# A change to a kernel

A Trainium2 kernel in raw Bass. Each change is traced through the code before it is run; then its result is given, and at the end why.

## The inputs

From the reference program:

~~~python
kernel_name = 'mk_adj_preln_d2_adj_512_576a16'
~~~

The reference program's inputs, by name, type and shape:

~~~text
x: float32 [4096, 512]
adj: float32 [4096, 4096]
L0_gnn_Wq: float32 [512, 512]
L0_gnn_bq: float32 [512]
L0_gnn_Wk: float32 [512, 512]
L0_gnn_bk: float32 [512]
L0_gnn_Wv: float32 [512, 512]
L0_gnn_bv: float32 [512]
L1_gnn_weight: float32 [512, 512]
L1_gnn_linear_i: float32 [1, 8, 64]
L1_gnn_linear_j: float32 [1, 8, 64]
~~~

## The kernel

This version passes the check below. Parts that the changes do not touch are left out, as marked.

~~~python
from contextlib import ExitStack
import concourse.bass as bass
from concourse import mybir
N, D, P = 4096, 512, 128
H, F = 8, 64
C = D // P
NT = N // P
BW = 512
NB = N // BW
Q = 4
NG = NT // Q
LAG = 2
SLOTS = 4
EPS = 1e-5
ALPHA = 0.2
BIG = 1e10
HALF = 0.5 / float(D) ** 0.5
G_UP = 1024.0
W_UP = 256.0
V_UP = 16.0
P_UP = 32768.0
class Count:
    def __init__(self, sem):
        self.sem, self.base, self.n = sem, 0, 0
    def inc(self, instruction, by=1):
        instruction.then_inc(self.sem, by)
        self.n += by
    def now(self):
        return self.base + self.n if self.n else self.base
    def enter(self, k, per):
        self.start, self.per = self.n, per
        self.base, self.n = k * per + self.start, 0
    def leave(self, times):
        assert self.n == self.per, (self.n, self.per)
        self.base, self.n = 0, self.start + times * self.per
class Tile:
    def __init__(self, k, off):
        self.t, self.par, self.n = 2 * k + off, off % 2, k + off // 2
def build(nc, x, adj, wq, bq, wk, bk, wv, bv, w1, lin_i, lin_j, out):
    f32, f16 = mybir.dt.float32, mybir.dt.float16
    i32, u32 = mybir.dt.int32, mybir.dt.uint32
    ALU, ACT, AX = mybir.AluOpType, mybir.ActivationFunctionType, mybir.AxisListType
    RMAX = bass.bass_isa.ReduceOp.max
    ds = bass.ds
    tt_dram = nc.dram_tensor("tt_scratch", (NT, P, 2 * C * P), f16, kind="Internal").ap()
    aijt_dram = nc.dram_tensor("aijt_scratch", (2 * H, N), f32, kind="Internal").ap()
    wh_dram = nc.dram_tensor("wh_scratch", (N, D), f32, kind="Internal").ap()
    with ExitStack() as ctx:
        def sb(name, shape, dt):
            return ctx.enter_context(nc.sbuf_tensor(name, shape, dt))
        def sem(name):
            return ctx.enter_context(nc.semaphore(name))
        ht = sb("ht", [P, 2, C, N], f16)
        v = sb("v", [P, 2, NT, D], f16)
        rows = sb("rows", [P, 2, N], f32)
# ... lines 56 to 62 left out
        whs = sb("whs", [P, D], f32)
        bvb = sb("bvb", [P, D], f32)
        h1s = sb("h1s", [P, 2, D], f16)
        h1t = sb("h1t", [P, 2, C, P], f16)
        ident = sb("ident", [P, P], f32)
        aij = sb("aij", [P, NT, 2 * H], f32)
        r_all = sb("r_all", [P, NT], f32)
        cm = sb("cm", [P, NB, 8], f32)
        ci = sb("ci", [P, NB, 8], u32)
        block_base = sb("block_base", [P, NB], f32)
        cidx = sb("cidx", [P, NB], f32)
        ceq = sb("ceq", [P, NB], f32)
        top = sb("top", [P, 8], f32)
        off2 = sb("off2", [P, 2], f32)
        idxf = sb("idxf", [P, 1], f32)
        idx_all = sb("idx_all", [P, NT], u32)
        gap_all = sb("gap_all", [P, NT], f32)
        bmax = sb("bmax", [P, NB], f32)
        rmax = sb("rmax", [P, 1], f32)
        shift = sb("shift", [P, 2], f32)
        sums = sb("sums", [P, 2, NB], f32)
# ... lines 84 to 105 left out
        split = gmat[:, :, :, :].rearrange("p a c n -> p (a c n)").rearrange("p (s a n) -> p s a n", s=SLOTS, a=2)
        pre = rows[:, :, :].rearrange("p a b -> p (a b)")
# ... lines 108 to 111 left out
        ttmp = [x1[:, :], y]
        bq_row, bk_row = x1[:, :], y
        w2b = whs
        rtmp = h1t[:, :, :, :].rearrange("p a c n -> p (a c n)").bitcast(f32)
        gath = ht[:, :, :, :].rearrange("p a c n -> p (a c n)").bitcast(f32)\
            .rearrange("p (t n) -> p t n", n=D)
        wh_all = vraw.rearrange("p (t n) -> p t n", n=D)
        bank = [ctx.enter_context(nc.psum_tensor(f"bank{i}", [P, BW], f32)) for i in range(8)]
        qk_ps, av_ps, wh_ps, aij_ps = bank[0:4], bank[4], bank[6], bank[7]
        wt_ps, g_ps, fold_ps, v_ps, t_ps = bank[2:8], bank[2:6], bank[6], bank[0:4], bank[4:8]
        big = ht[:, :, :, :].rearrange("p a c n -> p (a c n)").bitcast(f32)
        ajb = [big[:, 0:N], big[:, N:2 * N]]
        terms = [rows[:, 1], big[:, 2 * N:3 * N]]
        offs = rows[:, 0]
        ptf = work[:, :].bitcast(f32)[:, 0:2 * BW].rearrange("p (s n) -> p s n", s=2)
        aijt = big[:, 3 * N:3 * N + BW]
        x_rows = x.rearrange("(t p) d -> t p d", p=P)
        x_groups = x.rearrange("(g q p) d -> g p q d", q=Q, p=P)
        adj_rows = adj.rearrange("(t p) n -> t p n", p=P)
        wh_rows = wh_dram.rearrange("(t p) d -> t p d", p=P)
# ... lines 132 to 149 left out
        qk_done, s_done, shift_ok, exp_done = sem("qk_done"), sem("s_done"), sem("shift_ok"), sem("exp_done")
        p_hi, p_lo, av_done = sem("p_hi"), sem("p_lo"), sem("av_done")
        pt_in = [sem(f"pt{s}_in") for s in range(SLOTS)]
        xb_ok, x1_ok, x1_out = sem("xb_ok"), sem("x1_ok"), sem("x1_out")
        x1_stats, rstd1_ok, h1_ok = sem("x1_stats"), sem("rstd1_ok"), sem("h1_ok")
        h1_hi, h1_lo, h1t_in, wh_mm, wh_ok, wh_out, aij_ok = (
            sem("h1_hi"), sem("h1_lo"), sem("h1t_in"), sem("wh_mm"), sem("wh_ok"), sem("wh_out"), sem("aij_ok"))
        dve_step, pool_step = sem("dve_step"), sem("pool_step")
        dve_stood, pool_stood, sp_stood = sem("dve_stood"), sem("pool_stood"), sem("sp_stood")
        red_ok, redall_ok, flag_ok = sem("red_ok"), sem("redall_ok"), sem("flag_ok")
        gath_in = [sem(f"gath{g}_in") for g in range(NG)]
        out_out = sem("out_out")
        ajt_mm, ajt_ok, ajt_out = sem("ajt_mm"), sem("ajt_ok"), sem("ajt_out")
        gen_wh_in, gen_adj_in, gen_x1_in, gen_off = sem("gen_wh_in"), sem("gen_adj_in"), sem("gen_x1_in"), sem("gen_off")
        gen_aj_in = [sem("gen_aj0_in"), sem("gen_aj1_in")]
        gen_sum, gen_term, gen_shift, gen_exp = sem("gen_sum"), sem("gen_term"), sem("gen_shift"), sem("gen_exp")
        gen_tr, gen_pt, gen_av, gen_y, gen_out = sem("gen_tr"), sem("gen_pt"), sem("gen_av"), sem("gen_y"), sem("gen_out")
        gen_step = sem("gen_step")
        block = ctx.enter_context(nc.Block())
        def general(eng):
            eng.wait_ge(flag_ok, 1)
            return eng.value_load(flag[0:1, 0:1], min_val=0, max_val=1) > 0
        LOOPS = NT // 2 - 1
        def main_phase(eng, step, counts=(), per=()):
            step(Tile(0, 0), None, None)
            step(Tile(0, 1), Tile(0, 0), None)
            step(Tile(0, 2), Tile(0, 1), Tile(0, 0))
            step(Tile(0, 3), Tile(0, 2), Tile(0, 1))
            with eng.Fori(1, LOOPS) as k:
                for c, n in zip(counts, per):
                    c.enter(k - 1, n)
                step(Tile(k, 2), Tile(k, 1), Tile(k, 0))
                step(Tile(k, 3), Tile(k, 2), Tile(k, 1))
            for c, n in zip(counts, per):
                c.leave(LOOPS - 1)
            step(None, Tile(0, NT - 1), Tile(0, NT - 2))
            step(None, None, Tile(0, NT - 1))
        @block.sync
        def _(sp):
            def load_w(m, w):
                sp.dma_start(wraw[:, m], w.rearrange("(c p) n -> p c n", p=P)).then_inc(w_in[m], 16)
            def load_xg(g, par):
                sp.dma_start(xg[:, par], x_groups[g]).then_inc(xg_in[par], 16)
            def load_tb(t):
                sp.dma_start(tb[:, t].rearrange("p a c n -> p (a c n)"), tt_dram[t]).then_inc(tb_in[t], 16)
            def load_row(t):
                for g in range(NB):
                    sp.dma_start(rows[:, t, g * BW:(g + 1) * BW], adj_rows[t][:, g * BW:(g + 1) * BW])\
                        .then_inc(adj_in[t][g], 16)
                sp.dma_start(xt[:, t], x_rows[t]).then_inc(x_in[t], 16)
# ... lines 200 to 204 left out
            for b, row in ((bq, bq_row), (bk, bk_row)):
                sp.dma_start(row, b.partition_broadcast(P)).then_inc(b_rows_in, 16)
            load_w(2, wv)
            load_xg(1, 1)
            load_w(3, w1)
            for n, lin in enumerate((lin_i, lin_j)):
                sp.dma_start(linb[:, n], lin.rearrange("a h f -> (a h f)").partition_broadcast(P)).then_inc(lin_in, 16)
            sp.dma_start(bvb[:, :], bv.partition_broadcast(P)).then_inc(bv_in, 16)
            def transpose_h(g):
                for q in range(Q):
                    sp.wait_ge(h_lo, Q * g + q + 1)
                    sp.sem_inc(sp_stood, 1)
                    sp.dma_start_transpose(
                        ht[:, :, :, ds((Q * g + q) * P, P)].rearrange("p a c n -> p (a c) n"),
                        hs[:, q].rearrange("p a n -> p (a n)")).then_inc(ht_in[q], 16)
            def reload_xg(g, par):
                sp.wait_ge(xg_used, Q * (g - 1))
                load_xg(g, par)
# ... lines 223 to 249 left out
            def transpose(ta, g):
                sp.wait_ge(p_lo, NB * ta.t + g + 1)
                sp.sem_inc(sp_stood, 1)
                if not (isinstance(ta.t, int) and ta.t == 0 and g < SLOTS):
                    sp.wait_ge(av_done, NB * ta.t + g + 1 - SLOTS)
                    sp.sem_inc(sp_stood, 1)
                sp.dma_start_transpose(pt[:, g % SLOTS].rearrange("p a (b n) -> p (a b) n", n=P),
                                       split[:, g % SLOTS].rearrange("p a n -> p (a n)"))\
                    .then_inc(pt_in[g % SLOTS], 16)
            def transpose_h1(tl):
                sp.wait_ge(h1_lo, tl.t + 1)
                sp.sem_inc(sp_stood, 1)
                if not (isinstance(tl.t, int) and tl.t == 0):
                    sp.wait_ge(wh_mm, tl.t)
                    sp.sem_inc(sp_stood, 1)
                sp.dma_start_transpose(h1t[:, :, :, :].rearrange("p a c n -> p (a c) n"),
                                       h1s[:, :, :].rearrange("p a n -> p (a n)")).then_inc(h1t_in, 16)
            def step(tq, ta, tl, last=False):
                more = tq is not None and not last
                for g in range(NB):
                    if ta is not None:
                        transpose(ta, g)
                    if ta is not None and more:
                        sp.dma_start(rows[:, ta.par, g * BW:(g + 1) * BW],
                                     adj_rows[ta.t + 2][:, g * BW:(g + 1) * BW]).then_inc(adj_in[ta.par][g], 16)
                    if tl is not None and g == 1:
                        sp.wait_ge(x1_ok, tl.t + 1)
                        sp.dma_start(out_rows[tl.t], x1[:, :]).then_inc(x1_out, 16)
                    if tl is not None and g == 3:
                        transpose_h1(tl)
                        if tq is not None:
                            sp.dma_start(xt[:, tl.par], x_rows[tl.t + 2]).then_inc(x_in[tl.par], 16)
                    if tl is not None and g == 6:
                        sp.wait_ge(wh_ok, tl.t + 1)
                        sp.dma_start(wh_rows[tl.t], whs[:, :]).then_inc(wh_out, 16)
                if more:
                    sp.wait_ge(qk_done, NB * (tq.t + 1))
                    sp.dma_start(tb[:, tq.par].rearrange("p a c n -> p (a c n)"), tt_dram[tq.t + 2])\
                        .then_inc(tb_in[tq.par], 16)
            step(Tile(0, 0), None, None)
            step(Tile(0, 1), Tile(0, 0), None)
# ... lines 291 to 296 left out
            for g in range(NB):
                transpose(ta, g)
                sp.dma_start(rows[:, ta.par, g * BW:(g + 1) * BW],
                             adj_rows[ta.t + 2][:, g * BW:(g + 1) * BW]).then_inc(adj_in[ta.par][g], 16)
                if g == 1:
                    sp.wait_ge(x1_ok, tl.t + 1)
# ... lines 303 to 306 left out
                if g == 6:
                    sp.wait_ge(wh_ok, tl.t + 1)
                    sp.dma_start(wh_rows[tl.t], whs[:, :]).then_inc(wh_out, 16)
            step(Tile(0, NT - 1), Tile(0, NT - 2), Tile(0, NT - 3), last=True)
            step(None, Tile(0, NT - 1), Tile(0, NT - 2))
            step(None, None, Tile(0, NT - 1))
            sp.wait_ge(x1_out, 16 * NT)
            sp.wait_ge(wh_out, 16 * NT)
            with sp.If(general(sp)):
                for b in range(C):
                    sp.wait_ge(ajt_ok, b + 1)
                    for n in range(NG):
                        t = NG * b + n
                        sp.dma_start(aijt_dram[:, t * P:(t + 1) * P],
                                     aijt[n * 2 * H:(n + 1) * 2 * H, b * P:(b + 1) * P]).then_inc(ajt_out, 16)
                sp.wait_ge(ajt_out, 16 * NT)
                sp.wait_ge(av_done, NB * NT)
                sp.dma_start(wh_all, wh_rows.rearrange("t p n -> p t n")).then_inc(gen_wh_in, 16)
                sp.wait_ge(p_lo, NB * NT)
                with sp.Fori(0, NT) as t:
                    sp.dma_start(offs, adj_rows[ds(t, 1)].rearrange("t p n -> p (t n)")).then_inc(gen_adj_in, 16)
                    sp.dma_start(x1[:, :], out_rows[ds(t, 1)].rearrange("t p n -> p (t n)")).then_inc(gen_x1_in, 16)
                    for h in range(H):
                        if h >= 2:
                            sp.wait_ge(gen_sum, H * t + h - 1)
                        sp.dma_start(ajb[h % 2], aijt_dram[H + h:H + h + 1, :].rearrange("a n -> (a n)")
                                     .partition_broadcast(P)).then_inc(gen_aj_in[h % 2], 16)
                    sp.wait_ge(gen_y, H * t + H)
                    sp.dma_start(out_rows[ds(t, 1)].rearrange("t p n -> p (t n)"), y).then_inc(gen_out, 16)
                sp.wait_ge(gen_out, 16 * NT)
            with sp.Else():
                sp.wait_ge(out_out, 16 * NG)
        @block.gpsimd
        def _(pool):
            step_n = Count(pool_step)
            def settle():
                pool.wait_ge(pool_step, step_n.now())
            pool.memset(ident[:, :], 0.0).then_inc(ident_0, 1)
            pool.memset(mhalf[:, :], -0.5)
            pool.iota(block_base[:, :], pattern=[[BW, NB]], base=0, channel_multiplier=0,
                      allow_small_or_imprecise_dtypes=True).then_inc(consts_ok, 1)
            pool.wait_ge(ident_0, 1)
            pool.affine_select(out=ident[:, :], in_=ident[:, :], compare_op=ALU.not_equal, fill=1.0,
                               base=0, pattern=[[-1, P]], channel_multiplier=1).then_inc(ident_ok, 1)
            pool.wait_ge(consts_ok, 1)
            def rsqrt(n, stats_sem, value, done):
                pool.wait_ge(stats_sem, value)
                pool.sem_inc(pool_stood, 1)
                step_n.inc(nc.gpsimd.tensor_scalar(rstd[:, 0:n], mv[:, 0:n, 1], EPS, None, op0=ALU.add))
                settle()
                nc.gpsimd.tensor_tensor(rstd[:, 0:n], rstd[:, 0:n], mhalf[:, 0:n], ALU.pow).then_inc(done, 1)
            def t_low(g):
                for c in range(C):
                    pool.wait_ge(t_hi, 4 * g + c + 1)
                    nc.gpsimd.tensor_tensor(
                        tst[:, :, 1, c, :], ttmp[c % 2].rearrange("p (q n) -> p q n", q=Q),
                        tst[:, :, 0, c, :], ALU.subtract).then_inc(t_lo, 1)
            rsqrt(Q, x_stats, 1, rstd_ok)
            pool.wait_ge(w_in[3], 16)
# ... lines 366 to 380 left out
            t_low(NG - 1)
            def step(tq, ta, tl):
                if ta is None and tl is None:
                    pool.wait_ge(bv_in, 16)
                if ta is not None:
                    pool.wait_ge(x_in[ta.par], 16 * (ta.n + 1))
                    nc.gpsimd.tensor_tensor(xt[:, ta.par], xt[:, ta.par], bvb[:, :], ALU.add).then_inc(xb_ok, 1)
                if tl is not None:
                    rsqrt(1, x1_stats, tl.t + 1, rstd1_ok)
            main_phase(pool, step, (step_n,), (2,))
            pool.wait_ge(red_ok, 1)
            nc.gpsimd.partition_all_reduce(redall[:, :], red[:, :], P, RMAX).then_inc(redall_ok, 1)
            pool.wait_ge(wh_out, 16 * NT)
            with pool.If(general(pool)):
                pool.wait_ge(gen_out, 16 * NT)
            with pool.Else():
                pool.wait_ge(qk_done, NB * NT)
                pool.wait_ge(x1_out, 16 * NT)
                def add_rows(g):
                    pool.wait_ge(gath_in[g], 16 * Q)
                    pool.dma_start(out_rows[g * Q:(g + 1) * Q].rearrange("t p n -> p t n"), gath[:, g * Q:(g + 1) * Q],
                                   accum_op=ALU.add).then_inc(out_out, 16)
                for t in range(NT):
                    pool.indirect_dma_start(out=gath[:, t], out_offset=None, in_=wh_dram[:, :],
                                            in_offset=bass.IndirectOffsetOnAxis(idx_all[:, t:t + 1], 0))\
                        .then_inc(gath_in[t // Q], 16)
                    if t % Q == Q - 1 and t // Q >= 1:
                        add_rows(t // Q - 1)
                add_rows(NG - 1)
        @block.scalar
        def _(act):
            for n in range(C + C // 2):
                act.wait_ge(wt_mm, n + 1)
                nc.scalar.activation(wt[:, n // C, n % C], wt_ps[n % 6][:, :], ACT.Copy).then_inc(wt_act, 1)
            def h_high(g, par, q):
                act.wait_ge(h_ok, Q * g + q + 1)
                if not (isinstance(g, int) and g == 0):
                    act.wait_ge(ht_in[q], 16 * g)
                nc.scalar.activation(hs[:, q, 0], xg[:, par, q], ACT.Relu).then_inc(h_hi, 1)
            def g_high(c):
                act.wait_ge(g_mm, c + 1)
                nc.scalar.activation(gmat[:, 0, c], g_ps[c][:, :], ACT.Copy, scale=HALF * G_UP).then_inc(g_hi, 1)
            def w_high(m, dst, done):
                act.wait_ge(w_in[m], 16)
                nc.scalar.activation(dst[:, 0], wraw[:, m], ACT.Copy, scale=W_UP).then_inc(done, 1)
            def group(g, par, more=True):
                for q in range(Q):
# ... lines 428 to 458 left out
            def exps(ta, g):
                nc.scalar.activation(rows[:, ta.par, g * BW:(g + 1) * BW], rows[:, ta.par, g * BW:(g + 1) * BW],
                                     ACT.Exp, scale=2.0, bias=shift[:, ta.par:ta.par + 1],
                                     accum_out=sums[:, ta.par, g:g + 1]).then_inc(exp_done, 1)
            def step(tq, ta, tl):
                if ta is not None:
                    act.wait_ge(shift_ok, ta.t + 1)
                    exps(ta, 0)
                for g in range(NB):
                    if ta is not None:
                        if g + 1 < NB:
                            exps(ta, g + 1)
                        act.wait_ge(exp_done, NB * ta.t + g + 1)
                        if not (isinstance(ta.t, int) and ta.t == 0 and g < SLOTS):
                            act.wait_ge(pt_in[g % SLOTS], 16 * (NB // SLOTS * ta.t + g // SLOTS))
                        nc.scalar.activation(split[:, g % SLOTS, 0], rows[:, ta.par, g * BW:(g + 1) * BW],
                                             ACT.Copy, scale=P_UP)\
                            .then_inc(p_hi, 1)
                    if tl is not None and g == 2:
                        act.wait_ge(h1_ok, tl.t + 1)
                        act.wait_ge(h1t_in, 16 * tl.t)
                        nc.scalar.activation(h1s[:, 0], xt[:, tl.par], ACT.Relu).then_inc(h1_hi, 1)
                    if tl is not None and g == 5:
                        act.wait_ge(wh_mm, tl.t + 1)
                        act.wait_ge(wh_out, 16 * tl.t)
                        nc.scalar.activation(whs[:, :], wh_ps[:, :], ACT.Copy, scale=1.0 / W_UP).then_inc(wh_ok, 1)
            main_phase(act, step)
            with act.If(general(act)):
                def add(t, h):
                    act.wait_ge(gen_aj_in[h % 2], 16 * (H // 2 * t + h // 2 + 1))
                    if h >= 2:
                        act.wait_ge(gen_tr, NB * (H * t + h - 1))
                    nc.scalar.activation(terms[h % 2], ajb[h % 2], ACT.Identity,
                                         bias=aij[:, ds(t, 1), h:h + 1].rearrange("p a b -> p (a b)")).then_inc(gen_sum, 1)
                with act.Fori(0, NT) as t:
                    add(t, 0)
                    for h in range(H):
                        if h + 1 < H:
                            add(t, h + 1)
                        act.wait_ge(gen_shift, H * t + h + 1)
                        nc.scalar.activation(terms[h % 2], terms[h % 2], ACT.Exp, bias=shift[:, h % 2:h % 2 + 1],
                                             accum_out=sums[:, h % 2, 0:1]).then_inc(gen_exp, 1)
# ... lines 501 to 507 left out
        def _(dve):
            chain = Count(dve_step)
            def link(ins):
                chain.inc(ins)
            def settle():
                dve.wait_ge(dve_step, chain.now())
            def alone():
                dve.sem_inc(dve_stood, 1)
# ... lines 516 to 525 left out
            def ln_apply(g, par, q):
                if q == 0:
                    dve.wait_ge(rstd_ok, g + 1)
                nc.vector.tensor_scalar(xg[:, par, q], xg[:, par, q], mv[:, q, 0:1], rstd[:, q:q + 1],
                                        op0=ALU.subtract, op1=ALU.mult).then_inc(h_ok, 1)
            def h_low(g, par, q):
                dve.wait_ge(h_hi, Q * g + q + 1)
                nc.vector.scalar_tensor_tensor(hs[:, q, 1], xg[:, par, q], 0.0, hs[:, q, 0],
                                               ALU.max, ALU.subtract).then_inc(h_lo, 1)
            def r_of(g, par, q):
                if not (isinstance(g, int) and g == 0 and q == 0):
                    dve.wait_ge(xg_used, Q * g + q)
                nc.vector.scalar_tensor_tensor(rtmp, xg[:, par, q], 0.0, w2b[:, :], ALU.max, ALU.mult,
                                               accum_out=r_all[:, ds(Q * g + q, 1)]).then_inc(xg_used, 1)
            def v_low(g, q):
                dve.wait_ge(v_hi, 4 * g + q + 1)
                nc.vector.scalar_tensor_tensor(
                    v[:, 1, ds(4 * g + q, 1), :].rearrange("p a n -> p (a n)"), v_ps[q][:, :], V_UP / W_UP,
                    v[:, 0, ds(4 * g + q, 1), :].rearrange("p a n -> p (a n)"), ALU.mult, ALU.subtract).then_inc(v_lo, 1)
            def t_evict(g, c):
                dve.wait_ge(t_mm, C * g + c + 1)
                if not (isinstance(g, int) and g == 0 and c < 2):
                    dve.wait_ge(t_lo, C * g + c - 1)
                nc.vector.tensor_scalar(ttmp[c % 2], t_ps[c][:, :], 1.0 / G_UP, u_half[:, c:c + 1],
                                        op0=ALU.mult, op1=ALU.add).then_inc(t_tmp, 1)
# ... lines 551 to 567 left out
            def g_low(c):
                dve.wait_ge(g_hi, c + 1)
                nc.vector.scalar_tensor_tensor(gmat[:, 1, c], g_ps[c][:, :], HALF * G_UP, gmat[:, 0, c],
                                               ALU.mult, ALU.subtract).then_inc(g_lo, 1)
            def split_low(m, dst, done):
                nc.vector.scalar_tensor_tensor(dst[:, 1].rearrange("p c n -> p (c n)"),
                                               wraw[:, m].rearrange("p c n -> p (c n)"), W_UP,
                                               dst[:, 0].rearrange("p c n -> p (c n)"),
                                               ALU.mult, ALU.subtract).then_inc(done, 1)
            def fold_lin(n):
                dve.wait_ge(w1lin_ok, n + 1)
                for c in range(C):
                    ins = nc.vector.tensor_reduce(wijf[:, c, n * H:(n + 1) * H],
                                                  w1lin[n][:, c].rearrange("p (h f) -> p h f", h=H), AX.X, ALU.add)
                link(ins)
# ... lines 583 to 635 left out
            chain.leave(NG // 2 - 2)
            group(NG - 2, 0)
            group(NG - 1, 1)
            dve.wait_ge(xg_used, NT)
            nc.vector.tensor_scalar(r_all[:, :], r_all[:, :], c_half[:, 0:1], None, op0=ALU.add).then_inc(r_ok, 1)
            dve.wait_ge(r_ok, 1)
            def step(tq, ta, tl):
                if tl is not None:
                    dve.wait_ge(exp_done, NB * (tl.t + 1))
                    link(nc.vector.reduce_sum(tot[:, 0:1], sums[:, tl.par], AX.X))
                    settle()
                    link(nc.vector.tensor_scalar(tot[:, 1:2], tot[:, 0:1], P_UP * V_UP, None, op0=ALU.mult))
                    settle()
                    link(nc.vector.reciprocal(rinv[:, 0:1], tot[:, 1:2]))
# ... lines 650 to 653 left out
                    nc.vector.scalar_tensor_tensor(x1[:, :], av_ps[:, :], rinv[:, 0:1], xt[:, tl.par],
                                                   ALU.mult, ALU.add).then_inc(x1_ok, 1)
                    dve.wait_ge(x1_ok, tl.t + 1)
                    link(nc.vector.bn_stats(stats[:, 0], x1[:, :]))
                    settle()
                    alone()
                    nc.vector.bn_aggr(mv[:, 0], stats[:, 0]).then_inc(x1_stats, 1)
                for g in range(NB):
                    if ta is not None:
                        dve.wait_ge(p_hi, NB * ta.t + g + 1)
                        nc.vector.scalar_tensor_tensor(split[:, g % SLOTS, 1], rows[:, ta.par, g * BW:(g + 1) * BW],
                                                       P_UP, split[:, g % SLOTS, 0],
                                                       ALU.mult, ALU.subtract).then_inc(p_lo, 1)
                    if tq is not None:
                        s = rows[:, tq.par, g * BW:(g + 1) * BW]
                        dve.wait_ge(adj_in[tq.par][g], 16 * (tq.n + 1))
                        alone()
                        link(nc.vector.max(cm[:, g], s))
                        settle()
                        alone()
                        nc.vector.max_index(ci[:, g], cm[:, g], s)
                        dve.wait_ge(qk_done, NB * tq.t + g + 1)
                        nc.vector.scalar_tensor_tensor(s, qk_ps[g % 4][:, :], r_all[:, ds(tq.t, 1)], s,
                                                       ALU.add, ALU.add).then_inc(s_done, 1)
                        dve.wait_ge(s_done, NB * tq.t + g + 1)
                        link(nc.vector.reduce_max(bmax[:, g:g + 1], s, AX.X))
                        if g == NB - 1:
# ... lines 681 to 693 left out
                    if tl is not None and g == 5:
                        dve.wait_ge(wh_mm, tl.t + 1)
                        nc.vector.tensor_scalar(aij[:, ds(tl.t, 1), :].rearrange("p a n -> p (a n)"),
                                                aij_ps[:, 0:2 * H], 1.0 / W_UP, None, op0=ALU.mult).then_inc(aij_ok, 1)
                if tq is not None:
                    settle()
# ... lines 700 to 704 left out
                    link(nc.vector.tensor_tensor(cidx[:, :], cidx[:, :], block_base[:, :], ALU.add))
                    link(nc.vector.tensor_scalar(off2[:, :], top[:, 0:2], 1.0, BIG, op0=ALU.subtract, op1=ALU.mult))
                    settle()
                    link(nc.vector.tensor_tensor(cidx[:, :], cidx[:, :], ceq[:, :], ALU.mult))
                    link(nc.vector.tensor_tensor(gap_all[:, ds(tq.t, 1)], off2[:, 0:1], off2[:, 1:2], ALU.subtract))
                    settle()
                    link(nc.vector.reduce_max(idxf[:, :], cidx[:, :], AX.X))
                    settle()
                    link(nc.vector.tensor_copy(idx_all[:, ds(tq.t, 1)], idxf[:, :]))
            per_step = 4 + 2 * NB + 1 + 8
            main_phase(dve, step, (chain,), (2 * per_step,))
            dve.wait_ge(aij_ok, NT)
            settle()
            nc.vector.tensor_reduce(red[:, 0:1], gap_all[:, :], AX.X, ALU.min, negate=True)
            nc.vector.tensor_reduce(red[:, 1:2], aij[:, :, 0:H], AX.XY, ALU.max, apply_absolute_value=True)
            nc.vector.tensor_reduce(red[:, 2:3], aij[:, :, H:2 * H], AX.XY, ALU.max, apply_absolute_value=True)
            nc.vector.memset(red[:, 3:4], 0.0).then_inc(red_ok, 1)
            dve.wait_ge(redall_ok, 1)
            link(nc.vector.tensor_tensor(flagf[:, 0:1], redall[:, 1:2], redall[:, 2:3], ALU.add))
            settle()
            link(nc.vector.tensor_scalar(flagf[:, 0:1], flagf[:, 0:1], 4.0, 200.0, op0=ALU.mult, op1=ALU.add))
            settle()
            link(nc.vector.tensor_tensor(flagf[:, 1:2], flagf[:, 0:1], redall[:, 0:1], ALU.add))
            settle()
            nc.vector.tensor_scalar(flag[:, :], flagf[:, 1:2], 0.0, None, op0=ALU.is_gt).then_inc(flag_ok, 1)
            with dve.If(general(dve)):
                for b in range(C):
                    dve.wait_ge(ajt_mm, b + 1)
                    nc.vector.tensor_copy(aijt[:, b * P:(b + 1) * P], bank[b][:, 0:P]).then_inc(ajt_ok, 1)
                def front(t, h):
                    s = terms[h % 2]
                    dve.wait_ge(gen_sum, H * t + h + 1)
                    gen.inc(nc.vector.scalar_tensor_tensor(s, s, ALPHA, s, ALU.mult, ALU.max))
# ... lines 738 to 744 left out
                def back(t, h):
                    dve.wait_ge(gen_exp, H * t + h + 1)
                    gen.inc(nc.vector.reciprocal(rinv[:, h % 2:h % 2 + 1], sums[:, h % 2, 0:1]))
                    dve.wait_ge(gen_step, gen.now())
                    dve.wait_ge(gen_av, NB * (H * t + h + 1))
                    o = slice(h * F, (h + 1) * F)
                    nc.vector.scalar_tensor_tensor(y[:, o], bank[4 + h % 2][:, 0:F], rinv[:, h % 2:h % 2 + 1], x1[:, o],
                                                   ALU.mult, ALU.add).then_inc(gen_y, 1)
                gen = Count(gen_step)
                with dve.Fori(0, NT) as t:
# ... lines 755 to 761 left out
                        if h >= 1:
                            back(t, h - 1)
                    back(t, H - 1)
                    dve.wait_ge(gen_out, 16 * (t + 1))
                gen.leave(NT)
            with dve.Else():
                dve.wait_ge(out_out, 16 * NG)
        @block.tensor
        def _(pe):
            def split_mm(dst, parts, cs, first=True, last=True):
                for n, c in enumerate(cs):
                    (ah, al), (bh, bl) = parts(c)
                    for m, (a, b) in enumerate(((ah, bh), (ah, bl), (al, bh))):
                        ins = nc.tensor.matmul(dst, a, b, start=first and n == 0 and m == 0,
                                               stop=last and n == len(cs) - 1 and m == 2)
                return ins
# ... lines 778 to 825 left out
            def step(tq, ta, tl):
                for g in range(NB):
                    if tq is not None:
                        if g == 0:
                            pe.wait_ge(tb_in[tq.par], 16 * (tq.n + 1))
                        if isinstance(tq.t, int) and tq.t == 0:
                            if g == 0:
                                pe.wait_ge(v_lo, NT)
                        if not (isinstance(tq.t, int) and tq.t == 0 and g < 4):
                            pe.wait_ge(s_done, NB * tq.t + g - 3)
                        j = slice(g * BW, (g + 1) * BW)
                        split_mm(qk_ps[g % 4][:, :],
                                 lambda c: ((tb[:, tq.par, 0, c], tb[:, tq.par, 1, c]), (ht[:, 0, c, j], ht[:, 1, c, j])),
                                 range(C)).then_inc(qk_done, 1)
                    if ta is not None:
                        if isinstance(ta.t, int) and ta.t == 0 and g == 0:
                            pe.wait_ge(t_tmp, NT)
                            pe.wait_ge(w1_lo, 1)
                            pe.wait_ge(wij_ok, 1)
                        if g >= LAG:
                            product(ta, g - LAG)
                    if tl is not None and g == 4:
                        pe.wait_ge(h1t_in, 16 * (tl.t + 1))
                        pe.wait_ge(aij_ok, tl.t)
                        pe.wait_ge(wh_ok, tl.t)
                        split_mm(wh_ps[:, :], lambda c: ((h1t[:, 0, c], h1t[:, 1, c]), (w1p[:, 0, c], w1p[:, 1, c])),
                                 range(C))
                        split_mm(aij_ps[:, 0:2 * H],
                                 lambda c: ((h1t[:, 0, c], h1t[:, 1, c]), (wij[:, 0, c], wij[:, 1, c])),
                                 range(C)).then_inc(wh_mm, 1)
                if ta is not None:
                    for g in range(NB - LAG, NB):
                        product(ta, g)
            def product(ta, g):
                pe.wait_ge(pt_in[g % SLOTS], 16 * (NB // SLOTS * ta.t + g // SLOTS + 1))
                if g == 0:
                    pe.wait_ge(x1_ok, ta.t)
                for b in range(BW // P):
                    j = g * (BW // P) + b
                    o = slice(b * P, (b + 1) * P)
                    ins = split_mm(av_ps[:, :],
                                   lambda c: ((pt[:, g % SLOTS, 0, o], pt[:, g % SLOTS, 1, o]), (v[:, 0, j], v[:, 1, j])),
                                   range(1), first=j == 0, last=j == NT - 1)
                ins.then_inc(av_done, 1)
            main_phase(pe, step)
            with pe.If(general(pe)):
                pe.wait_ge(aij_ok, NT)
                pe.wait_ge(s_done, NB * NT)
                pe.wait_ge(p_lo, NB * NT)
                flat = aij[:, :, :].rearrange("p t n -> p (t n)")
                for b in range(C):
                    nc.tensor.transpose(bank[b][:, 0:P], flat[:, b * P:(b + 1) * P], ident[:, :]).then_inc(ajt_mm, 1)
                pe.wait_ge(ajt_ok, C)
                pe.wait_ge(x1_ok, NT)
                pe.wait_ge(gen_wh_in, 16)
                with pe.Fori(0, NT) as t:
                    for h in range(H):
# ... lines 883 to 885 left out
                        for g in range(NB + 1):
                            if g < NB:
                                if NB * h + g >= 4:
                                    pe.wait_ge(gen_pt, NB * (H * t + h) + g - 3)
                                for b in range(BW // P):
                                    j = g * BW + b * P
                                    ins = nc.tensor.transpose(bank[g % 4][:, b * P:(b + 1) * P],
                                                              terms[h % 2][:, j:j + P], ident[:, :])
                                ins.then_inc(gen_tr, 1)
                            if g >= 1:
                                pe.wait_ge(gen_pt, NB * (H * t + h) + g)
                                for b in range(BW // P):
                                    j = (g - 1) * (BW // P) + b
                                    ins = nc.tensor.matmul(bank[4 + h % 2][:, 0:F], ptf[:, (g - 1) % 2, b * P:(b + 1) * P],
                                                           wh_all[:, j, h * F:(h + 1) * F], start=j == 0, stop=j == NT - 1)
                                ins.then_inc(gen_av, 1)
                    pe.wait_ge(gen_y, H * (t + 1))
_INS = ['x', 'adj', 'L0_gnn_Wq', 'L0_gnn_bq', 'L0_gnn_Wk', 'L0_gnn_bk', 'L0_gnn_Wv', 'L0_gnn_bv',
        'L1_gnn_weight', 'L1_gnn_linear_i', 'L1_gnn_linear_j']
_OUTS = [((N, D), 'float32')]
def kernel(**inputs):
    import numpy as _np
    import concourse.bacc as _bacc
    from concourse import mybir as _mybir
# ... lines 910 to 912 left out
    for name in _INS:
        a = _np.ascontiguousarray(inputs[name])
        arrays[f"in_{name}_dram"] = a
        args.append(nc.dram_tensor(f"in_{name}_dram", a.shape, _mybir.dt.from_np(a.dtype), kind="ExternalInput").ap())
    for i, (shape, dtype) in enumerate(_OUTS):
        dt = _mybir.dt.from_np(_np.dtype(dtype))
        args.append(nc.dram_tensor(f"out_{i}_dram", shape, dt, kind="ExternalOutput").ap())
# ... lines 920 to 923 left out
~~~

## The check

Each version is built for the chip and then run in the instruction-level simulator with its race detector on. The run must end, and the outputs must be finite and agree with the reference within bounds. A version can fail by a data race, a semaphore race, a deadlock, NaN or inf, wrong values, a read of memory that it has not written, or a refusal by the build. The simulator fills memory that was never written with NaN and refuses most reads of bytes that still belong to an earlier tile.

## Change 1, to the kernel above

~~~diff
--- before.py
+++ after.py
@@ -10,6 +10,7 @@
 Q = 4
 NG = NT // Q
 LAG = 2
+SPLIT_1, SPLIT_2 = 16, 24
 SLOTS = 4
 EPS = 1e-5
 ALPHA = 0.2
@@ -18,6 +19,7 @@
 G_UP = 1024.0
 W_UP = 256.0
 V_UP = 16.0
+LATE_UP = 16.0
 P_UP = 32768.0
 class Count:
     def __init__(self, sem):
@@ -44,6 +46,7 @@
     ds = bass.ds
     tt_dram = nc.dram_tensor("tt_scratch", (NT, P, 2 * C * P), f16, kind="Internal").ap()
     aijt_dram = nc.dram_tensor("aijt_scratch", (2 * H, N), f32, kind="Internal").ap()
+    idx_dram = nc.dram_tensor("idx_scratch", (NT, P), f16, kind="Internal").ap()
     wh_dram = nc.dram_tensor("wh_scratch", (N, D), f32, kind="Internal").ap()
     with ExitStack() as ctx:
         def sb(name, shape, dt):
@@ -74,7 +77,9 @@
         ceq = sb("ceq", [P, NB], f32)
         top = sb("top", [P, 8], f32)
         off2 = sb("off2", [P, 2], f32)
-        idxf = sb("idxf", [P, 1], f32)
+        idxf_all = sb("idxf_all", [P, NT], f32)
+        idx16 = sb("idx16", [NT, P], f16)
+        pcol = sb("pcol", [P, 1], f32)
         idx_all = sb("idx_all", [P, NT], u32)
         gap_all = sb("gap_all", [P, NT], f32)
         bmax = sb("bmax", [P, NB], f32)
@@ -115,10 +120,14 @@
         rtmp = h1t[:, :, :, :].rearrange("p a c n -> p (a c n)").bitcast(f32)
         gath = ht[:, :, :, :].rearrange("p a c n -> p (a c n)").bitcast(f32)\
             .rearrange("p (t n) -> p t n", n=D)
+        late = h1s
+        idx_row = pre[:, 0:N // 2].bitcast(f16)
+        one_hot = pre[:, N // 2:N].bitcast(f16)
         wh_all = vraw.rearrange("p (t n) -> p t n", n=D)
         bank = [ctx.enter_context(nc.psum_tensor(f"bank{i}", [P, BW], f32)) for i in range(8)]
         qk_ps, av_ps, wh_ps, aij_ps = bank[0:4], bank[4], bank[6], bank[7]
         wt_ps, g_ps, fold_ps, v_ps, t_ps = bank[2:8], bank[2:6], bank[6], bank[0:4], bank[4:8]
+        idxt_ps, fix_ps = bank[5], bank[0:4]
         big = ht[:, :, :, :].rearrange("p a c n -> p (a c n)").bitcast(f32)
         ajb = [big[:, 0:N], big[:, N:2 * N]]
         terms = [rows[:, 1], big[:, 2 * N:3 * N]]
@@ -157,6 +166,10 @@
         dve_step, pool_step = sem("dve_step"), sem("pool_step")
         dve_stood, pool_stood, sp_stood = sem("dve_stood"), sem("pool_stood"), sem("sp_stood")
         red_ok, redall_ok, flag_ok = sem("red_ok"), sem("redall_ok"), sem("flag_ok")
+        aij_zero, wh_zero = sem("aij_zero"), sem("wh_zero")
+        idx_ok, idxt_mm, idx16_ok, idx16_out = sem("idx_ok"), sem("idxt_mm"), sem("idx16_ok"), sem("idx16_out")
+        idx_row_in, one_hot_ok = sem("idx_row_in"), sem("one_hot_ok")
+        late_hi, late_lo, fix_mm, sum_ok = sem("late_hi"), sem("late_lo"), sem("fix_mm"), sem("sum_ok")
         gath_in = [sem(f"gath{g}_in") for g in range(NG)]
         out_out = sem("out_out")
         ajt_mm, ajt_ok, ajt_out = sem("ajt_mm"), sem("ajt_ok"), sem("ajt_out")
@@ -170,7 +183,7 @@
             eng.wait_ge(flag_ok, 1)
             return eng.value_load(flag[0:1, 0:1], min_val=0, max_val=1) > 0
         LOOPS = NT // 2 - 1
-        def main_phase(eng, step, counts=(), per=()):
+        def main_phase(eng, step, counts=(), per=(), before=None, between=None):
             step(Tile(0, 0), None, None)
             step(Tile(0, 1), Tile(0, 0), None)
             step(Tile(0, 2), Tile(0, 1), Tile(0, 0))
@@ -182,7 +195,11 @@
                 step(Tile(k, 3), Tile(k, 2), Tile(k, 1))
             for c, n in zip(counts, per):
                 c.leave(LOOPS - 1)
+            if before:
+                before()
             step(None, Tile(0, NT - 1), Tile(0, NT - 2))
+            if between:
+                between()
             step(None, None, Tile(0, NT - 1))
         @block.sync
         def _(sp):
@@ -210,6 +227,8 @@
             for n, lin in enumerate((lin_i, lin_j)):
                 sp.dma_start(linb[:, n], lin.rearrange("a h f -> (a h f)").partition_broadcast(P)).then_inc(lin_in, 16)
             sp.dma_start(bvb[:, :], bv.partition_broadcast(P)).then_inc(bv_in, 16)
+            sp.wait_ge(aij_zero, 1)
+            sp.dma_start(wh_rows[NT - 1], aij[:, :, :].rearrange("p t n -> p (t n)")).then_inc(wh_zero, 16)
             def transpose_h(g):
                 for q in range(Q):
                     sp.wait_ge(h_lo, Q * g + q + 1)
@@ -269,6 +288,13 @@
                 for g in range(NB):
                     if ta is not None:
                         transpose(ta, g)
+                    if ta is not None and tq is None and g == 1:
+                        sp.wait_ge(idx16_ok, 1)
+                        sp.dma_start(idx_dram, idx16[:, :]).then_inc(idx16_out, 16)
+                    if ta is not None and tq is None and g == 5:
+                        sp.wait_ge(idx16_out, 16)
+                        sp.dma_start(idx_row, idx_dram.rearrange("t p -> (t p)").partition_broadcast(P))\
+                            .then_inc(idx_row_in, 16)
                     if ta is not None and more:
                         sp.dma_start(rows[:, ta.par, g * BW:(g + 1) * BW],
                                      adj_rows[ta.t + 2][:, g * BW:(g + 1) * BW]).then_inc(adj_in[ta.par][g], 16)
@@ -279,7 +305,7 @@
                         transpose_h1(tl)
                         if tq is not None:
                             sp.dma_start(xt[:, tl.par], x_rows[tl.t + 2]).then_inc(x_in[tl.par], 16)
-                    if tl is not None and g == 6:
+                    if tl is not None and g == 6 and not (tq is None and ta is None):
                         sp.wait_ge(wh_ok, tl.t + 1)
                         sp.dma_start(wh_rows[tl.t], whs[:, :]).then_inc(wh_out, 16)
                 if more:
@@ -311,8 +337,13 @@
             step(None, Tile(0, NT - 1), Tile(0, NT - 2))
             step(None, None, Tile(0, NT - 1))
             sp.wait_ge(x1_out, 16 * NT)
-            sp.wait_ge(wh_out, 16 * NT)
             with sp.If(general(sp)):
+                for g in range(NG):
+                    sp.wait_ge(gath_in[g], 16 * Q)
+                sp.wait_ge(wh_ok, NT)
+                sp.dma_start(wh_rows[NT - 1], whs[:, :]).then_inc(wh_out, 16)
+                sp.wait_ge(wh_out, 16 * NT)
+                sp.wait_ge(one_hot_ok, 1)
                 for b in range(C):
                     sp.wait_ge(ajt_ok, b + 1)
                     for n in range(NG):
@@ -344,6 +375,9 @@
             pool.memset(ident[:, :], 0.0).then_inc(ident_0, 1)
             pool.memset(mhalf[:, :], -0.5)
             pool.iota(block_base[:, :], pattern=[[BW, NB]], base=0, channel_multiplier=0,
+                      allow_small_or_imprecise_dtypes=True)
+            pool.memset(aij[:, :, :], 0.0).then_inc(aij_zero, 1)
+            pool.iota(pcol[:, :], pattern=[[1, 1]], base=0, channel_multiplier=1,
                       allow_small_or_imprecise_dtypes=True).then_inc(consts_ok, 1)
             pool.wait_ge(ident_0, 1)
             pool.affine_select(out=ident[:, :], in_=ident[:, :], compare_op=ALU.not_equal, fill=1.0,
@@ -387,26 +421,30 @@
                     nc.gpsimd.tensor_tensor(xt[:, ta.par], xt[:, ta.par], bvb[:, :], ALU.add).then_inc(xb_ok, 1)
                 if tl is not None:
                     rsqrt(1, x1_stats, tl.t + 1, rstd1_ok)
-            main_phase(pool, step, (step_n,), (2,))
+            def gather(t0, t1):
+                for t in range(t0, t1):
+                    pool.indirect_dma_start(out=gath[:, t], out_offset=None, in_=wh_dram[:, :],
+                                            in_offset=bass.IndirectOffsetOnAxis(idx_all[:, t:t + 1], 0))\
+                        .then_inc(gath_in[t // Q], 16)
+            def first_gathers():
+                pool.wait_ge(idx_ok, 1)
+                pool.wait_ge(qk_done, NB * NT)
+                pool.wait_ge(wh_zero, 16)
+                pool.wait_ge(wh_out, 16 * (NT - 1))
+                gather(0, SPLIT_1)
+            main_phase(pool, step, (step_n,), (2,), between=first_gathers)
+            gather(SPLIT_1, SPLIT_2)
             pool.wait_ge(red_ok, 1)
             nc.gpsimd.partition_all_reduce(redall[:, :], red[:, :], P, RMAX).then_inc(redall_ok, 1)
-            pool.wait_ge(wh_out, 16 * NT)
+            gather(SPLIT_2, NT)
             with pool.If(general(pool)):
                 pool.wait_ge(gen_out, 16 * NT)
             with pool.Else():
-                pool.wait_ge(qk_done, NB * NT)
                 pool.wait_ge(x1_out, 16 * NT)
-                def add_rows(g):
-                    pool.wait_ge(gath_in[g], 16 * Q)
+                for g in range(NG):
+                    pool.wait_ge(sum_ok, Q * (g + 1))
                     pool.dma_start(out_rows[g * Q:(g + 1) * Q].rearrange("t p n -> p t n"), gath[:, g * Q:(g + 1) * Q],
                                    accum_op=ALU.add).then_inc(out_out, 16)
-                for t in range(NT):
-                    pool.indirect_dma_start(out=gath[:, t], out_offset=None, in_=wh_dram[:, :],
-                                            in_offset=bass.IndirectOffsetOnAxis(idx_all[:, t:t + 1], 0))\
-                        .then_inc(gath_in[t // Q], 16)
-                    if t % Q == Q - 1 and t // Q >= 1:
-                        add_rows(t // Q - 1)
-                add_rows(NG - 1)
         @block.scalar
         def _(act):
             for n in range(C + C // 2):
@@ -480,6 +518,10 @@
                         nc.scalar.activation(h1s[:, 0], xt[:, tl.par], ACT.Relu).then_inc(h1_hi, 1)
                     if tl is not None and g == 5:
                         act.wait_ge(wh_mm, tl.t + 1)
+                        if ta is None:
+                            act.wait_ge(h1t_in, 16 * NT)
+                            nc.scalar.activation(late[:, 0], wh_ps[:, :], ACT.Copy, scale=LATE_UP / W_UP)\
+                                .then_inc(late_hi, 1)
                         act.wait_ge(wh_out, 16 * tl.t)
                         nc.scalar.activation(whs[:, :], wh_ps[:, :], ACT.Copy, scale=1.0 / W_UP).then_inc(wh_ok, 1)
             main_phase(act, step)
@@ -639,7 +681,15 @@
             dve.wait_ge(xg_used, NT)
             nc.vector.tensor_scalar(r_all[:, :], r_all[:, :], c_half[:, 0:1], None, op0=ALU.add).then_inc(r_ok, 1)
             dve.wait_ge(r_ok, 1)
+            def p_low(ta, g):
+                dve.wait_ge(p_hi, NB * ta.t + g + 1)
+                nc.vector.scalar_tensor_tensor(split[:, g % SLOTS, 1], rows[:, ta.par, g * BW:(g + 1) * BW],
+                                               P_UP, split[:, g % SLOTS, 0],
+                                               ALU.mult, ALU.subtract).then_inc(p_lo, 1)
             def step(tq, ta, tl):
+                ahead = 2 if tq is None and ta is not None else 0
+                for g in range(ahead):
+                    p_low(ta, g)
                 if tl is not None:
                     dve.wait_ge(exp_done, NB * (tl.t + 1))
                     link(nc.vector.reduce_sum(tot[:, 0:1], sums[:, tl.par], AX.X))
@@ -659,11 +709,12 @@
                     alone()
                     nc.vector.bn_aggr(mv[:, 0], stats[:, 0]).then_inc(x1_stats, 1)
                 for g in range(NB):
-                    if ta is not None:
-                        dve.wait_ge(p_hi, NB * ta.t + g + 1)
-                        nc.vector.scalar_tensor_tensor(split[:, g % SLOTS, 1], rows[:, ta.par, g * BW:(g + 1) * BW],
-                                                       P_UP, split[:, g % SLOTS, 0],
-                                                       ALU.mult, ALU.subtract).then_inc(p_lo, 1)
+                    if ta is not None and g >= ahead:
+                        p_low(ta, g)
+                    if ta is not None and tq is None and g == 3:
+                        dve.wait_ge(idxt_mm, 1)
+                        nc.vector.tensor_scalar(idx16[:, :], idxt_ps[0:NT, 0:P], float((NT - 1) * P), None,
+                                                op0=ALU.subtract).then_inc(idx16_ok, 1)
                     if tq is not None:
                         s = rows[:, tq.par, g * BW:(g + 1) * BW]
                         dve.wait_ge(adj_in[tq.par][g], 16 * (tq.n + 1))
@@ -708,17 +759,27 @@
                     link(nc.vector.tensor_tensor(cidx[:, :], cidx[:, :], ceq[:, :], ALU.mult))
                     link(nc.vector.tensor_tensor(gap_all[:, ds(tq.t, 1)], off2[:, 0:1], off2[:, 1:2], ALU.subtract))
                     settle()
-                    link(nc.vector.reduce_max(idxf[:, :], cidx[:, :], AX.X))
+                    link(nc.vector.reduce_max(idxf_all[:, ds(tq.t, 1)], cidx[:, :], AX.X))
                     settle()
-                    link(nc.vector.tensor_copy(idx_all[:, ds(tq.t, 1)], idxf[:, :]))
+                    link(nc.vector.tensor_copy(idx_all[:, ds(tq.t, 1)], idxf_all[:, ds(tq.t, 1)]))
             per_step = 4 + 2 * NB + 1 + 8
-            main_phase(dve, step, (chain,), (2 * per_step,))
+            dve.wait_ge(wh_zero, 16)
+            def all_argmax():
+                settle()
+                dve.sem_inc(idx_ok, 1)
+            def make_one_hot():
+                dve.wait_ge(idx_row_in, 16)
+                nc.vector.tensor_scalar(one_hot, idx_row, pcol[:, 0:1], None, op0=ALU.is_equal).then_inc(one_hot_ok, 1)
+            main_phase(dve, step, (chain,), (2 * per_step,), before=all_argmax, between=make_one_hot)
             dve.wait_ge(aij_ok, NT)
             settle()
             nc.vector.tensor_reduce(red[:, 0:1], gap_all[:, :], AX.X, ALU.min, negate=True)
             nc.vector.tensor_reduce(red[:, 1:2], aij[:, :, 0:H], AX.XY, ALU.max, apply_absolute_value=True)
             nc.vector.tensor_reduce(red[:, 2:3], aij[:, :, H:2 * H], AX.XY, ALU.max, apply_absolute_value=True)
             nc.vector.memset(red[:, 3:4], 0.0).then_inc(red_ok, 1)
+            dve.wait_ge(late_hi, 1)
+            nc.vector.scalar_tensor_tensor(late[:, 1], wh_ps[:, :], LATE_UP / W_UP, late[:, 0],
+                                           ALU.mult, ALU.subtract).then_inc(late_lo, 1)
             dve.wait_ge(redall_ok, 1)
             link(nc.vector.tensor_tensor(flagf[:, 0:1], redall[:, 1:2], redall[:, 2:3], ALU.add))
             settle()
@@ -728,6 +789,8 @@
             settle()
             nc.vector.tensor_scalar(flag[:, :], flagf[:, 1:2], 0.0, None, op0=ALU.is_gt).then_inc(flag_ok, 1)
             with dve.If(general(dve)):
+                for g in range(NG):
+                    dve.wait_ge(gath_in[g], 16 * Q)
                 for b in range(C):
                     dve.wait_ge(ajt_mm, b + 1)
                     nc.vector.tensor_copy(aijt[:, b * P:(b + 1) * P], bank[b][:, 0:P]).then_inc(ajt_ok, 1)
@@ -765,7 +828,12 @@
                     dve.wait_ge(gen_out, 16 * (t + 1))
                 gen.leave(NT)
             with dve.Else():
-                dve.wait_ge(out_out, 16 * NG)
+                for t in range(NT):
+                    dve.wait_ge(fix_mm, t + 1)
+                    if t % Q == 0:
+                        dve.wait_ge(gath_in[t // Q], 16 * Q)
+                    nc.vector.scalar_tensor_tensor(gath[:, t], fix_ps[t % 4][:, :], 1.0 / LATE_UP, gath[:, t],
+                                                   ALU.mult, ALU.add).then_inc(sum_ok, 1)
         @block.tensor
         def _(pe):
             def split_mm(dst, parts, cs, first=True, last=True):
@@ -867,7 +935,10 @@
                                    lambda c: ((pt[:, g % SLOTS, 0, o], pt[:, g % SLOTS, 1, o]), (v[:, 0, j], v[:, 1, j])),
                                    range(1), first=j == 0, last=j == NT - 1)
                 ins.then_inc(av_done, 1)
-            main_phase(pe, step)
+            def transpose_argmax():
+                pe.wait_ge(idx_ok, 1)
+                nc.tensor.transpose(idxt_ps[0:NT, 0:P], idxf_all[:, :], ident[:, :]).then_inc(idxt_mm, 1)
+            main_phase(pe, step, before=transpose_argmax)
             with pe.If(general(pe)):
                 pe.wait_ge(aij_ok, NT)
                 pe.wait_ge(s_done, NB * NT)
@@ -900,6 +971,17 @@
                                                            wh_all[:, j, h * F:(h + 1) * F], start=j == 0, stop=j == NT - 1)
                                 ins.then_inc(gen_av, 1)
                     pe.wait_ge(gen_y, H * (t + 1))
+            with pe.Else():
+                pe.wait_ge(late_lo, 1)
+                pe.wait_ge(one_hot_ok, 1)
+                pe.wait_ge(s_done, NB * NT)
+                for t in range(NT):
+                    if t >= 4:
+                        pe.wait_ge(sum_ok, t - 3)
+                    for a in range(2):
+                        ins = nc.tensor.matmul(fix_ps[t % 4][:, :], one_hot[:, t * P:(t + 1) * P], late[:, a],
+                                               start=a == 0, stop=a == 1)
+                    ins.then_inc(fix_mm, 1)
 _INS = ['x', 'adj', 'L0_gnn_Wq', 'L0_gnn_bq', 'L0_gnn_Wk', 'L0_gnn_bk', 'L0_gnn_Wv', 'L0_gnn_bv',
         'L1_gnn_weight', 'L1_gnn_linear_i', 'L1_gnn_linear_j']
 _OUTS = [((N, D), 'float32')]
~~~

### Trace

1. Hunks in order.
 - Constants SPLIT_1=16, SPLIT_2=24, LATE_UP. New DRAM `idx_dram` (32,128) f16.
 - SBUF: `idxf_all` [128,32] replaces `idxf`; `idx16` [32,128] f16 and `pcol` [128,1] are added, under 0.5 KiB per partition.
 - Aliases: `late = h1s`; `idx_row` and `one_hot` are the two halves of rows[:,0]; `idxt_ps`=bank 5; `fix_ps`=banks 0-3. Thirteen semaphores.
 - `main_phase` gains `before` and `between`.
 - SP: zeros into wh_rows[31], index store and broadcast reload, the last wh store moved into the general branch.
 - Pool: memset of aij, iota of pcol, gathers moved earlier, accumulating stores wait on `sum_ok`.
 - ACT: `late[:,0]`.
 - DVE: `p_low` ahead by two, idx16, one-hot, `late[:,1]`, final sums.
 - PE: argmax transpose, 64 correction matmuls.

2. Zero rows. Pool runs `memset(aij…).then_inc(aij_zero, 1)`, SP waits for it and copies aij, 32·16 = 512 floats per partition, to wh_rows[31], also [128,512]. Could DVE overwrite aij during that read? DVE executes `dve.wait_ge(wh_zero, 16)` before its main phase, and the printed aij eviction is inside that phase. Ordered.

3. `consts_ok` moved from block_base's iota to pcol's. pcol is read by DVE in `make_one_hot`. Pool passes `pool.wait_ge(consts_ok, 1)` before any rsqrt, and DVE waits on `rstd_ok` in ln_apply, so both iotas precede DVE's reads.

4. Argmax hand-over. LOOPS=15, so the loop runs k=1..14 and its last tiles are 30 and 31. After that `c.leave(14)` restores the chain count, and `all_argmax` calls `settle()` then increments idx_ok. The links per step are unchanged: reduce_max and tensor_copy are still one link each, and p_low has none. Every column of idxf_all and idx_all is therefore complete at idx_ok. PE's `transpose_argmax` takes [128,32] f32 with a 128×128 identity to `idxt_ps[0:NT, 0:P]`, [32,128]. Bank 5 is not among qk, av, wh or aij banks; its earlier use as t_ps ended before `pe.wait_ge(t_tmp, NT)`.

5. Does PE's wait on idx_ok close a cycle? DVE reaches it after step(31,30,29), which needs qk_done to 256 and wh_mm(29). PE has issued both in the same step, before `before()`. No cycle there.

6. SP at ta=31, g=1 waits `idx16_ok`. DVE produces it at its g=3, after p_low(2) and p_low(3). These need p_hi 251 and 252, with pt_in[2], pt_in[3] at 16·62, from tile 30's second round, already issued by SP. ACT at g=2 needs h1_ok(30); DVE's lines for it are partly left out (step), and depend on rstd1_ok, which Pool produces in step(None,31,30), before `first_gathers`. Nothing printed on that path needs SP's g≥1 work. SP then goes on, and at g=5 waits idx16_out and issues the broadcast.

7. May idx_row overwrite rows[:,0] while tile 30 is still read? At g=5 `transpose` has waited p_lo ≥ 8·31+6 = 254. All of tile 30's p_lo increments are at most 248, and each p_low waited on its p_hi, so both ACT and DVE have finished with rows[:,0]. one_hot uses the other half, written by DVE after idx_row_in. Tile 31 lies in rows[:,1]. In the general branch SP waits one_hot_ok before loading `offs`.

8. Arithmetic of the selection. Index minus 3968 lies in −3968..127. The f16 rounding above 2048 in magnitude leaves the value negative; 0..127 are exact. Comparing with the partition number gives one_hot[k, t·128+p]. As lhsT it is [128,128], rhs `late[:, a]` is [128,512], so output row p is late[idx]. For other tiles the sum is zero, and the gather supplies the row. The scale is 16/256 in, 1/16 out. The values agree.

9. Gathers. gath covers all 64 KiB of ht. Pool waits qk_done 256, so the last ht reader is done, then wh_zero and wh_out 16·31. SP stores tiles 0..30 only, `not (tq is None and ta is None)`, so 496 is exactly the total then possible; the 32nd store in the general branch follows all gath_in waits. Does Pool block anyone meanwhile? wh_out(30) needs wh_ok(31), from ACT and PE; Pool's rsqrt for tile 31 is wanted only later. No cycle. Pool then gathers 16..23, reduces on red_ok, gathers 24..31. DVE increments red_ok before it waits late_hi, so that link is free too.

10. late. ACT at tile 31, g=5 waits wh_mm 32 and h1t_in 512, so the transpose has finished reading h1s. DVE's `late[:, 1]` write follows late_hi, which carries the same order. PE waits late_lo and one_hot_ok before the matmuls.

11. Bank 6 at that place. ACT increments late_hi, then waits wh_out 496 and reads `wh_ps` again for whs. DVE waits `late_hi` only, and reads `wh_ps` for late[:,1]. Nothing orders these two reads. The Trainium skill's PSUM page counts ScalarE read against VectorE read of one bank and quadrant as a collision. By rough times: from wh_mm, ACT needs about 0.6 µs for late and 0.6 µs for whs; DVE spends the aij eviction, three reduces and a memset first, roughly 1 µs. Overlap is possible but narrow. The bytes are only read, and bank 6 has no later writer in the printed code, so no value depends on the order. It is a real silicon hazard; as a memory race it has no write on either side. It stays open as the main risk.

12. Final sums. fix_ps[t%4] is rewritten at t=4 after sum_ok ≥ 1, at t=31 after sum_ok ≥ 28, which is tile 27, same bank 3. The first use waits s_done 256, the last DVE read of qk banks. DVE waits fix_mm t+1 and the group's gath_in at 64 before reading gath. Pool's group g waits sum_ok 4(g+1), and x1_out 512 before accumulating. SP waits out_out 128 in its Else. Closed.

13. General branch: SP and DVE wait all gath_in before ajb or aijt reuse ht; ACT follows gen_aj_in. whs is stored after wh_ok 32, then wh_out 512. The `pe.Else` follows its If directly. Operands: DVE's tensor inputs take at most one from PSUM; Pool touches SBUF only; matmul operands are both f16.

14. Weighing. Data flow, counts and buffer reuse all close. The riskiest new memory access is the broadcast into rows[:,0], closed by `sp.wait_ge(p_lo, NB * ta.t + g + 1)` at g=5. The remaining doubt is the unordered ACT and DVE reads of bank 6; should the detector count read against read, the failure would be B. With no write involved, the forecast leans to a pass.

Verdict before the run: it passes the check (chance of passing: 62 in 100).

### Result

The version failed with a data race.

~~~text
PsumBankConflict: PSUM bank conflict (core 0): DVE READ(bank6) and the earlier Activation READ(bank6) both use PSUM bank 6, partitions 0-31, and nothing orders them: the earlier instruction is Activation instruction #685 and engine DVE is only synchronized with Activation instructions through #684.
Prior Instruction I-1856 : ACT Activation wait:S[wh_out]>=496 out=[dt.float32@whs_set:[[512, 128], [1, 512]]] in=[dt.float32@bank6_set:[[512, 128], [1, 512]], 0, 0.00390625, 0] func=ActivationFunctionType.Copy  update:S[wh_ok]++1
Current Instruction I-3934 : DVE TensorScalarPtr wait:S[late_hi]>=1 out=[dt.float16@h1s_set+512:[[1024, 128], [1, 512]]] in=[dt.float32@bank6_set:[[512, 128], [1, 512]], 0.0625, dt.float16@h1s_set:[[1024, 128], [1, 512]]] op0=AluOpType.mult reverse0=False op1=AluOpType.subtract reverse1=False apply_transpose=False is_tensor_scalar_addr=False is_scalar_tensor_tensor=True is_tensor_tensor_scan=False negate_second_output=False  update:S[late_lo]++1
~~~

## Trying a fix

Step 11 found this: Activation #685, the `whs` copy that waits `wh_out` 496, and DVE's `late[:, 1]` both read bank 6, while `late_hi` covers Activation only through #684. DVE must also wait for `wh_ok` 32, which #685 increments; no other printed place repeats the slip.

~~~diff
--- before.py
+++ after.py
@@ -779,4 +779,5 @@
             nc.vector.memset(red[:, 3:4], 0.0).then_inc(red_ok, 1)
             dve.wait_ge(late_hi, 1)
+            dve.wait_ge(wh_ok, NT)
             nc.vector.scalar_tensor_tensor(late[:, 1], wh_ps[:, :], LATE_UP / W_UP, late[:, 0],
                                            ALU.mult, ALU.subtract).then_inc(late_lo, 1)
~~~

The 32nd `wh_ok` increment belongs to the reported Activation read, so DVE's read of bank 6 now follows it. That read needs `late_hi` and `wh_out` 496, neither of which depends on `late_lo`, so no cycle closes; `red_ok` is already out. No count or space changes. The remaining risk is a second fault in the later one-hot matmuls, sums or accumulating stores, whose printed waits appear complete. Chance of passing: 85 in 100.

The patched version passed the check.

The run confirms that the unordered pair of reads on bank 6 was the only fault the check met; the patched version was not run on a chip. The added wait cures it and keeps the change whole. It gives up any overlap of DVE's `late[:, 1]` with the `whs` copy and its wait for tile 30's store. An `act.wait_ge(late_lo, 1)` before the last `whs` copy would order them the other way.

## Why change 1 failed

The deciding rule is on the Trainium skill's PSUM page: two engines must not be in one bank and quadrant at once, even when both only read. Before the change, in the printed code, ACT alone read `wh_ps` in the main phase, and DVE's nearby eviction used `aij_ps`, bank 7. On a chip the page measured colliding reads returning mostly wrong data; overlap here depends on timing.

The trace in hindsight. Step 11 found the exact pair and then discounted it: "The bytes are only read, and bank 6 has no later writer in the printed code, so no value depends on the order." The conclusion is false by the page the step had just cited. The step also set the case against "a memory race", although the check counts PSUM bank conflicts between unordered accesses as data races. Its rough times could not settle it: an order needs a wait, and none was there. Step 14 carried the error into the verdict with "With no write involved". Step 1 miscounts: the diff adds twelve semaphores, not thirteen; nothing in the verdict rests on it.

To carry over. When a change brings a second engine to a PSUM bank, check that its access is ordered, one way or the other, against every access of the other engine to that bank and quadrant. A wait for the instruction that produced its data does not cover a later access, and two reads collide as well.
